# A change to a kernel

A Trainium2 kernel in raw Bass. Each change is traced through the code before it is run; then its result is given, and at the end why.

## The inputs

From the reference program:

~~~python
kernel_name = 'mk_adj_preln_d2_adj_256_968a5a'
_drawn_inputs = setup_inputs
def setup_inputs(seed: int = 0):
    np.random.seed(seed)
    _w = jnp.asarray
    def _rec_inputs():
        import jax
        import jax.numpy as jnp
        _gk = jax.random.key(seed)
        x = -0.0002928 + 1 * jax.random.normal(jax.random.fold_in(_gk, 1), (8, 2048, 256), jnp.float32)
        _w = (1.0 + jnp.arange(2048, dtype=jnp.float32)) ** -0.5
        _w = _w / _w.mean()
        _pij = jnp.clip(0.00195312 * _w[:, None] * _w[None, :], 0.0, 1.0)
        _a = jax.random.uniform(jax.random.fold_in(_gk, 2), (8, 2048, 2048)) < _pij
        adj = _a.astype(jnp.int32)
        return x, adj
    x, adj = _rec_inputs()
    def _L0_gnn_setup():
        import jax, jax.numpy as jnp
        import numpy as np
        NEG_INF = -1000000000.0
        SLOPE = 0.2
        key = jax.random.key(seed)
        k1, k2, k3, k4 = jax.random.split(key, 4)
        B, N, Fin, Fout = (16, 1024, 256, 256)
        h = jax.random.normal(k1, (B, N, Fin), dtype=jnp.float32)
        adj = jax.random.randint(k2, (B, N, N), 0, 2, dtype=jnp.int32)
        W = jax.random.normal(k3, (Fin, Fout), dtype=jnp.float32) * (1.0 / np.sqrt(Fin))
        a = jax.random.normal(k4, (2 * Fout,), dtype=jnp.float32) * (1.0 / np.sqrt(2 * Fout))
        return {'h': h, 'adj': adj, 'W': W, 'a': a}
    _L0_gnn_all = _L0_gnn_setup()
    _L0_gnn_in = {k: v for k, v in _L0_gnn_all.items() if k in ('W', 'a', )}
    del _L0_gnn_all
    def _L1_gnn_setup():
        import jax, jax.numpy as jnp
        import numpy as np
        IN_F = 256
        OUT_F = 256
        ALPHA = 0.2
        def _xavier(key, shape, gain=1.414):
            fan_in, fan_out = (shape[0], shape[1])
            limit = gain * np.sqrt(6.0 / (fan_in + fan_out))
            return jax.random.uniform(key, shape, jnp.float32, -limit, limit)
        key = jax.random.key(seed)
        k1, k2, k3, k4 = jax.random.split(key, 4)
        B, N = (8, 2048)
        h = jax.random.normal(k1, (B, N, IN_F), jnp.float32)
        adj = jax.random.randint(k2, (B, N, N), 0, 2, jnp.int32)
        W = _xavier(k3, (IN_F, OUT_F))
        a = _xavier(k4, (2 * OUT_F, 1))
        return {'h': h, 'adj': adj, 'W': W, 'a': a}
    _L1_gnn_all = _L1_gnn_setup()
    _L1_gnn_in = {k: v for k, v in _L1_gnn_all.items() if k in ('W', 'a', )}
    del _L1_gnn_all
    return {
        "x": x,
        "adj": adj,
        "L0_gnn_W": _L0_gnn_in["W"],
        "L0_gnn_a": _L0_gnn_in["a"],
        "L1_gnn_W": _L1_gnn_in["W"],
        "L1_gnn_a": _L1_gnn_in["a"],
    }
def setup_inputs(seed=0):
    import zlib
    import numpy as np
    out = dict(_drawn_inputs(seed))
    spreads = {}
    factors = {}
    for name, (base, spread) in spreads.items():
        noise = np.random.default_rng([zlib.crc32(name.encode()), seed]).standard_normal(out[name].shape)
        drawn = base * np.exp(spread * noise) if base else spread * noise
        out[name] = jnp.asarray(drawn.astype(out[name].dtype))
    for name, factor in factors.items():
        out[name] = (out[name] * factor).astype(out[name].dtype)
    return out
~~~

## The kernel

This version passes the check below. Parts that the changes do not touch are left out, as marked.

~~~python
from contextlib import ExitStack
import concourse.bass as bass
from concourse import mybir
from concourse.alu_op_type import AluOpType as ALU
F32 = mybir.dt.float32
F32R = mybir.dt.float32r
BF16 = mybir.dt.bfloat16
U8 = mybir.dt.uint8
ACT = mybir.ActivationFunctionType
AX = mybir.AxisListType.X
P = 128
SLOPE = 0.2
EPS = 1e-5
FLOOR = -80.0
class Phase:
    def __init__(self, p, odd, layer, graph, parity):
        self.p, self.odd, self.layer, self.graph, self.parity = p, odd, layer, graph, parity
        self.prev = self.next = None
        self.late_adj = None
        self.early_adj = None
def gat_kernel(nc, x, adj, w_l0, a_l0, w_l1, a_l1, out):
    B, N, F = x.shape
    T = N // P
    CH = 512
    NC = N // CH
    TC = CH // P
    NQ = T // 2
    STEPS = NC * NQ
    COLS = NC * T
    K2 = F // P
    FW = F + 2
    FV = F + 1
    XS = 4
    GS = 4
    NS = 2
    TILE_AT = {1 + (9 * t) // 8: t for t in range(T)}
    STEP_OF = {t: s for s, t in TILE_AT.items()}
    REDUCE_AT = STEP_OF[T - 1] + 3
    FACTOR_AT = REDUCE_AT + 1
    EXP_AT = FACTOR_AT + 2
    SPREAD_AT = EXP_AT + 1
    HIGH_AT = STEPS - NQ + 1
    REST_AT = HIGH_AT + 2
    assert 3 * NQ <= SPREAD_AT < STEPS and EXP_AT < HIGH_AT
    scratch = nc.dram_tensor("beta_rows", (T, P), F32).ap()
# ... lines 46 to 49 left out
    with ctx:
        def sb(name, shape, dt=F32):
            return ctx.enter_context(nc.sbuf_tensor(name, shape, dt))
        def pb(name, shape, dt=F32):
            return ctx.enter_context(nc.psum_tensor(name, shape, dt))
        def sem(name):
            return ctx.enter_context(nc.semaphore(name))
        adj_t = sb("adj_t", [P, 2, T, N], U8)
        adj_in = sb("adj_in", [P, NS, N], BF16)
        xres = sb("xres", [P, 2, T, F])
        x_in = sb("x_in", [P, XS, F])
# ... lines 61 to 63 left out
        v_hi = sb("v_hi", [P, T, FW], F32R)
        v_lo = sb("v_lo", [P, T, FW], F32R)
        beta_b = sb("beta_b", [P, N])
        g_full = sb("g_full", [P, GS, CH])
        g_hi = sb("g_hi", [P, GS, CH], F32R)
        g_lo = sb("g_lo", [P, GS, CH], F32R)
        wcat = sb("wcat", [P, 2, K2, FW])
        ident_f = sb("ident_f", [P, P])
        ident_b = sb("ident_b", [P, P], BF16)
        ones = sb("ones", [P, P])
        hmean_b = sb("hmean_b", [P, K2, P])
        wh_mean = sb("wh_mean", [P, 2, FV])
# ... lines 76 to 94 left out
        r_col = sb("r_col", [P, 2, T])
# ... lines 96 to 99 left out
        acc = [pb(f"acc{t}", [P, 512]) for t in range(TC)]
        ps_h = pb("ps_h", [P, K2, P + P])
        ps_w = pb("ps_w", [P, 512])
        ps_a = [pb(f"ps_a{h}", [P, NQ, P], BF16) for h in range(2)]
        setup_dma = sem("setup_dma")
        consts_made = sem("consts_made")
        wcat_made = sem("wcat_made")
# ... lines 107 to 138 left out
        v_lo_made = sem("v_lo_made")
        g_made = sem("g_made")
        g_hi_made = sem("g_hi_made")
        g_lo_made = sem("g_lo_made")
        col_done = sem("col_done")
        acc_done = sem("acc_done")
        acc_kept = sem("acc_kept")
        fix_steps = sem("fix_steps")
# ... lines 147 to 150 left out
        block = ctx.enter_context(nc.Block())
        def wait(eng, semaphore, value):
            if isinstance(value, int) and value <= 0:
                return
            eng.wait_ge(semaphore, value)
        def make(p, odd, layer, graph):
            return Phase(p, odd, layer, graph, graph % 2)
        def opening():
            a, b, c = make(0, 0, 0, 0), make(1, 1, 0, 1), make(2, 0, 1, 0)
            a.next, b.prev, b.next, c.prev = b, a, c, b
            a.early_adj, a.late_adj = 0, 1
            b.early_adj = 1
            return [a, b]
        def middle(r):
            a, b = make(2 * r, 0, 1, r - 1), make(2 * r + 1, 1, 0, r + 1)
            a.prev, a.next, b.prev = make(2 * r - 1, 1, 0, r), b, a
            b.next = make(2 * r + 2, 0, 1, r)
            a.late_adj, b.early_adj = r + 1, r + 1
            return [a, b]
        def closing():
            a, b = make(2 * B - 2, 0, 1, B - 2), make(2 * B - 1, 1, 1, B - 1)
            a.prev, a.next, b.prev = make(2 * B - 3, 1, 0, B - 1), b, a
            return [a, b]
        def program(eng, phase):
            for ph in opening():
                phase(ph)
            with eng.Fori(1, B - 1) as r:
                for ph in middle(r):
                    phase(ph)
            for ph in closing():
                phase(ph)
        def adj_jobs(ph, s):
            if ph.early_adj is not None and s < 16 and s % 2 == 0:
                return [(ph.early_adj, T // 2 + s // 2)]
            if ph.late_adj is not None and s >= 16 and s % 2 == 0:
                return [(ph.late_adj, (s - 16) // 2)]
            return []
        def before(ph, c):
            return (ph, c - 1) if c else (ph.prev, NC - 1)
        @block.sync
        def _(sp):
            for n, (w, a) in enumerate(((w_l0, a_l0), (w_l1, a_l1))):
                with nc.allow_non_contiguous_dma(reason="rows of W and both halves of a for all partitions"):
                    sp.dma_start(wcat[:, n, :, 0:F], w.rearrange("(k p) o -> p k o", p=P)).then_inc(setup_dma, 16)
                    sp.dma_start(g_full[:, n, :], a.partition_broadcast(P)).then_inc(setup_dma, 16)
            def x_tile(n, graph, t):
                j = 16 * n + t
                wait(sp, h_made, j - XS + 1)
                sp.dma_start(x_in[:, t % XS, :], x_rows[graph, :, t, :]).then_inc(x_loaded[t % XS], 16)
            def residual(graph, parity, c):
                if not (isinstance(graph, int) and graph < 2):
                    sp.wait_ge(out_stored[c], 16 * (graph - 1))
                    sp.wait_ge(out_made, 16 * (graph - 2) + 4 * c + 4)
                sp.dma_start(xres[:, parity, TC * c:TC * c + TC, :],
                             x_rows[graph, :, TC * c:TC * c + TC, :]).then_inc(res_loaded[c], 16)
            def store(graph, parity, c):
                sp.wait_ge(out_made, 16 * graph + 4 * c + 4)
                sp.dma_start(out_rows[graph, :, TC * c:TC * c + TC, :],
                             xres[:, parity, TC * c:TC * c + TC, :]).then_inc(out_stored[c], 16)
            def beta(n):
                sp.wait_ge(beta_kept, n + 1)
                sp.dma_start(scratch, beta_r[:, :]).then_inc(beta_stored, 16)
                sp.wait_ge(beta_stored, 16 * (n + 1))
                lot = 3 * TC
                sp.dma_start(beta_b[:, 0:lot * P],
                             scratch[0:lot, :].rearrange("t p -> (t p)").partition_broadcast(P)).then_inc(beta_in_012, 16)
            def beta_rest(n):
                wait(sp, g_made, COLS * n)
                lot = 3 * TC
                sp.dma_start(beta_b[:, lot * P:N],
                             scratch[lot:T, :].rearrange("t p -> (t p)").partition_broadcast(P)).then_inc(beta_in_3, 16)
            def phase(ph):
                nxt = ph.next
                if ph.layer == 0:
                    for c in range(NC - 1):
                        residual(ph.graph, ph.parity, c)
                if ph.prev is not None and ph.prev.layer == 1:
                    store(ph.prev.graph, ph.prev.parity, NC - 1)
                if ph.layer == 0:
                    residual(ph.graph, ph.parity, NC - 1)
                if nxt is not None and nxt.layer == 0:
                    for t in range(T):
                        x_tile(nxt.p, nxt.graph, t)
                if ph.layer == 1:
                    store(ph.graph, ph.parity, 0)
                if nxt is not None:
                    beta(nxt.p)
                if ph.layer == 1:
                    store(ph.graph, ph.parity, 1)
                    if nxt is None:
                        store(ph.graph, ph.parity, 2)
                if nxt is not None:
                    beta_rest(nxt.p)
                if ph.layer == 1 and nxt is not None:
                    store(ph.graph, ph.parity, 2)
# ... lines 246 to 254 left out
        def _(pool):
            def adj_load(graph, t):
                j = 16 * graph + t
                wait(pool, adj_turned, 2 * (j - NS) + 2)
                pool.dma_start(adj_in[:, t % NS, :], adj_rows[graph, t, :, :]).then_inc(adj_loaded[t % NS], 16)
            adj_load(0, 0)
            adj_load(0, 1)
            nc.gpsimd.memset(ones[:], 1.0)
            nc.gpsimd.memset(minus_half[:], -0.5)
            nc.gpsimd.memset(eps[:], EPS)
            nc.gpsimd.memset(zero[:], 0.0)
            nc.gpsimd.memset(ident_f[:], 0.0).then_inc(consts_made, 1)
            pool.wait_ge(consts_made, 1)
            nc.gpsimd.affine_select(out=ident_f[:], in_=ident_f[:], compare_op=ALU.not_equal, fill=1.0, base=0,
                                    pattern=[[-1, P]], channel_multiplier=1).then_inc(consts_made, 1)
            pool.wait_ge(consts_made, 2)
            nc.gpsimd.tensor_copy(ident_b[:], ident_f[:]).then_inc(consts_made, 1)
            pool.wait_ge(consts_made, 3)
            def tile_rstd(n, t):
                j, q = 16 * n + t, t % 8
                pool.wait_ge(moments_made, j + 1)
                wait(pool, h_made, j - 7)
                col = slice(q, q + 1)
                nc.gpsimd.tensor_tensor(vareps[:, col], moment[:, q, 1:2], eps[:], ALU.add).then_inc(rstd_steps, 1)
                pool.wait_ge(rstd_steps, 4 * j + 1)
                nc.gpsimd.tensor_tensor(rstd[:, col], vareps[:, col], minus_half[:], ALU.pow).then_inc(rstd_steps, 1)
                pool.wait_ge(rstd_steps, 4 * j + 2)
                nc.gpsimd.tensor_tensor(scaled[:, col], moment[:, q, 0:1], rstd[:, col],
                                        ALU.mult).then_inc(rstd_steps, 1)
                pool.wait_ge(rstd_steps, 4 * j + 3)
                nc.gpsimd.tensor_tensor(shift[:, col], zero[:], scaled[:, col], ALU.subtract).then_inc(rstd_steps, 1)
            def phase(ph):
                for s in range(STEPS):
                    for graph, t in adj_jobs(ph, s):
                        adj_load(graph, t)
                    if ph.next is not None and s in TILE_AT:
                        tile_rstd(ph.next.p, TILE_AT[s])
            for t in range(T):
                tile_rstd(0, t)
                if NS <= t + NS < T // 2:
                    adj_load(0, t + NS)
            program(pool, phase)
        @block.vector
        def _(dve):
            def edge_weights(ph, c, kt):
                k = COLS * ph.p + T * c + kt
                if kt == 0:
                    dve.wait_ge(adj_kept, 32 * ph.graph + 8 * c + 8)
                    dve.wait_ge(beta_in_012 if c < NC - 1 else beta_in_3, 16 * (ph.p + 1))
                    dve.wait_ge(factors_made, ph.p + 1)
                wait(dve, g_lo_made, k - GS + 1)
                nc.vector.scalar_tensor_tensor(
                    out=g_full[:, kt % GS, :], in0=beta_b[:, CH * c:CH * c + CH],
                    scalar=r_col[:, ph.odd, kt:kt + 1], in1=adj_t[:, ph.parity, kt, CH * c:CH * c + CH],
                    op0=ALU.max, op1=ALU.mult).then_inc(g_made, 1)
            def edge_weights_ahead(ph, s, i):
                if s + 1 < STEPS:
                    edge_weights(ph, (s + 1) // NQ, 2 * ((s + 1) % NQ) + i)
                elif ph.next is not None:
                    edge_weights(ph.next, 0, i)
            def edge_rest(ph, c, kt):
                k = COLS * ph.p + T * c + kt
                dve.wait_ge(g_hi_made, k + 1)
                wait(dve, col_done, k - GS + 1)
                nc.vector.tensor_tensor(g_lo[:, kt % GS, :], g_full[:, kt % GS, :],
                                        g_hi[:, kt % GS, :].bitcast(F32), ALU.subtract).then_inc(g_lo_made, 1)
            def rows_ready(ph, t):
                if ph.layer == 0:
                    dve.wait_ge(x_loaded[t % XS], 16 * (T // XS * ph.graph + t // XS + 1))
                else:
                    dve.wait_ge(x1_made, 16 * ph.graph + t + 1)
                wait(dve, rstd_steps, 4 * (16 * ph.p + t - 7))
            def tile_stats(ph, t):
                src = x_in[:, t % XS, :] if ph.layer == 0 else xres[:, ph.parity, t, :]
                nc.vector.bn_stats(stat[:, t % 8, :], src).then_inc(stats_made, 1)
            def stats_ready(ph, t):
                dve.wait_ge(stats_made, 16 * ph.p + t + 1)
            def tile_moments(t):
                nc.vector.bn_aggr(moment[:, t % 8, :], stat[:, t % 8, :]).then_inc(moments_made, 1)
            def reduce(n):
                dve.wait_ge(wh_kept, 16 * n + 16)
                nc.vector.tensor_reduce(out=htot[:], in_=hsum[:, :, :], axis=AX, op=ALU.add).then_inc(reduced, 1)
                nc.vector.tensor_reduce(out=fmax[:], in_=wh[:, :, F + 1], axis=AX, op=ALU.max).then_inc(reduced, 1)
            def top(n):
                dve.wait_ge(fmax_turned, n + 1)
                nc.vector.tensor_reduce(out=fmax_top[:], in_=ps_w[0:1, 0:P], axis=AX, op=ALU.max).then_inc(top_made, 1)
            def arguments(n):
                dve.wait_ge(top_spread, n + 1)
                nc.vector.tensor_copy(fmax_all[:], ps_w[:, P:P + 1]).then_inc(fmax_made, 1)
                dve.wait_ge(fmax_made, n + 1)
                nc.vector.tensor_scalar(f2_rel[:], wh[:, :, F + 1], fmax_all[:], FLOOR,
                                        ALU.subtract, ALU.max).then_inc(args_made, 1)
                nc.vector.tensor_scalar(f1_top[:], wh[:, :, F], fmax_all[:], 0.0,
                                        ALU.add, ALU.max).then_inc(args_made, 1)
                dve.wait_ge(args_made, 2 * n + 2)
                nc.vector.memset(wh[:, :, F:F + 1], 1.0).then_inc(one_made, 1)
            def values_rest(n, m):
                for kt in (2 * m, 2 * m + 1):
                    dve.wait_ge(v_hi_made, 16 * n + kt + 1)
                    nc.vector.scalar_tensor_tensor(
                        out=v_lo[:, kt, 0:FV], in0=wh[:, kt, 0:FV], scalar=v_col[:, kt:kt + 1],
                        in1=v_hi[:, kt, 0:FV].bitcast(F32), op0=ALU.mult, op1=ALU.subtract).then_inc(v_lo_made, 1)
            def chunk_end(ph, c, q):
# ... lines 358 to 381 left out
                if q in (5, 7) and ph.layer == 1:
                    lot = (q - 5, q - 4)
                    j = 16 * ph.graph + 4 * c
                    for t in lot:
                        dve.wait_ge(elu_parts, j + t + 1)
                        e = expy[:, t % 2, :]
                        nc.vector.scalar_tensor_tensor(out=e, in0=e, scalar=1.0, in1=acc_sb[:, t, 0:F],
                                                       op0=ALU.min, op1=ALU.add).then_inc(elu_half, 1)
                    for t in lot:
                        dve.wait_ge(elu_half, j + t + 1)
                        row = xres[:, ph.parity, TC * c + t, :]
                        nc.vector.scalar_tensor_tensor(out=row, in0=expy[:, t % 2, :], scalar=-1.0, in1=row,
                                                       op0=ALU.add, op1=ALU.add).then_inc(out_made, 1)
            def phase(ph):
                for s in range(STEPS):
                    c, q = s // NQ, s % NQ
                    has_tile = ph.next is not None and s + 1 in TILE_AT
                    if has_tile:
                        rows_ready(ph.next, TILE_AT[s + 1])
                    edge_weights_ahead(ph, s, 0)
                    if has_tile:
                        tile_stats(ph.next, TILE_AT[s + 1])
                    edge_rest(ph, c, 2 * q)
                    if has_tile:
                        stats_ready(ph.next, TILE_AT[s + 1])
                    edge_weights_ahead(ph, s, 1)
                    edge_rest(ph, c, 2 * q + 1)
                    if has_tile:
                        tile_moments(TILE_AT[s + 1])
                    late, at = before(ph, c)
                    if late is not None:
                        chunk_end(late, at, q)
                    if s < REST_AT + NQ - STEPS and ph.prev is not None:
                        values_rest(ph.p, STEPS - REST_AT + s)
                    if ph.next is not None:
                        if s == REDUCE_AT:
                            reduce(ph.next.p)
                        if s == FACTOR_AT:
                            top(ph.next.p)
                        if s == FACTOR_AT + 1:
                            arguments(ph.next.p)
                        if s >= REST_AT:
                            values_rest(ph.next.p, s - REST_AT)
            dve.wait_ge(setup_dma, 64)
            for n in range(2):
                for k in range(K2):
                    for i in range(2):
                        ins = nc.vector.tensor_tensor_reduce(
                            out=g_full[:, 2 + n, F * i:F * i + F], in0=wcat[:, n, k, 0:F],
                            in1=g_full[:, n, F * i:F * i + F], scale=1.0, scalar=0.0, op0=ALU.mult, op1=ALU.add,
                            accum_out=wcat[:, n, k, F + i:F + i + 1])
                        ins.then_inc(wcat_made, 1)
                        dve.wait_ge(wcat_made, 4 * n + 2 * k + i + 1)
            nc.vector.memset(v_hi[:, :, F + 1:F + 2].bitcast(F32), 1.0)
            nc.vector.memset(v_lo[:, :, F + 1:F + 2].bitcast(F32), 0.0)
            nc.vector.memset(wh_mean[:, :, F:F + 1], 1.0).then_inc(vconst_made, 1)
            dve.wait_ge(vconst_made, 1)
            first = opening()[0]
            for t in range(T):
                rows_ready(first, t)
                tile_stats(first, t)
                stats_ready(first, t)
                tile_moments(t)
            reduce(0)
            top(0)
            arguments(0)
# ... lines 448 to 456 left out
        def _(act):
            def adj_keep(graph, t):
                j = 16 * graph + t
                for h in range(2):
                    act.wait_ge(adj_turned, 2 * j + h + 1)
                    nc.scalar.activation(adj_t[:, graph % 2, NQ * h:NQ * h + NQ, P * t:P * t + P], ps_a[h][:, :, :],
                                         ACT.Copy).then_inc(adj_kept, 1)
            def tile_normalise(ph, t):
                j, q = 16 * ph.p + t, t % 8
                act.wait_ge(rstd_steps, 4 * j + 4)
                wait(act, h_turned, j - 1)
                src = x_in[:, t % XS, :] if ph.layer == 0 else xres[:, ph.parity, t, :]
                nc.scalar.activation(hrow[:, t % 2, :], src, ACT.Relu, bias=shift[:, q:q + 1],
                                     scale=rstd[:, q:q + 1]).then_inc(h_made, 1)
            def tile_columns(ph, t):
                j = 16 * ph.p + t
                act.wait_ge(h_turned, j + 1)
                wait(act, wh_done, j)
                if t == 0:
                    wait(act, reduced, 2 * ph.p)
                for k in range(K2):
                    ins = nc.scalar.activation(hcol[:, k, :], ps_h[:, k, 0:P], ACT.Copy,
                                               accum_out=hsum[:, k, t:t + 1])
                ins.then_inc(hcol_made, 1)
            def tile_keep(ph, t):
                j = 16 * ph.p + t
                act.wait_ge(wh_done, j + 1)
                wait(act, v_lo_made, j - 15)
                nc.scalar.activation(wh[:, t, :], ps_w[:, 0:FW], ACT.Copy).then_inc(wh_kept, 1)
            def factors(ph):
                n = ph.p
                act.wait_ge(args_made, 2 * n + 2)
                nc.scalar.activation(r_col[:, ph.odd, :], f2_rel[:], ACT.Exp, scale=1.0 - SLOPE)
                nc.scalar.activation(v_col[:], f2_rel[:], ACT.Exp, scale=SLOPE)
                nc.scalar.activation(beta_c[:], f1_top[:], ACT.Exp, scale=SLOPE - 1.0).then_inc(factors_made, 1)
                act.wait_ge(reduced, 2 * n + 2)
                for k in range(K2):
                    ins = nc.scalar.activation(hmean_b[:, k, :], ones[:], ACT.Copy, scale=htot[:, k:k + 1])
                ins.then_inc(hmean_made, 1)
            def spread(ph):
                n = ph.p
                act.wait_ge(beta_turned, n + 1)
                wait(act, beta_stored, 16 * n)
                nc.scalar.activation(beta_r[:], ps_w[0:T, 0:P], ACT.Copy).then_inc(beta_kept, 1)
                act.wait_ge(mean_done, n + 1)
                nc.scalar.activation(wh_mean[:, ph.odd, 0:F], ps_h[:, 0, 0:F], ACT.Copy,
                                     scale=1.0 / N).then_inc(mean_kept, 1)
            def values_high(n, m):
                act.wait_ge(one_made, n + 1)
                act.wait_ge(factors_made, n + 1)
                wait(act, col_done, COLS * (n - 1) + 3 * T + 2 * m + 2)
                for kt in (2 * m, 2 * m + 1):
                    nc.scalar.activation(v_hi[:, kt, 0:FV], wh[:, kt, 0:FV], ACT.Copy,
                                         scale=v_col[:, kt:kt + 1]).then_inc(v_hi_made, 1)
            def edge_high(ph, c, kt):
                k = COLS * ph.p + T * c + kt
                act.wait_ge(g_made, k + 1)
                wait(act, col_done, k - GS + 1)
                nc.scalar.activation(g_hi[:, kt % GS, :], g_full[:, kt % GS, :], ACT.Copy).then_inc(g_hi_made, 1)
            def edge_high_ahead(ph, s, i):
                if s + 1 < STEPS:
                    edge_high(ph, (s + 1) // NQ, 2 * ((s + 1) % NQ) + i)
                elif ph.next is not None:
                    edge_high(ph.next, 0, i)
            def acc_keep(ph, c):
                k = NC * ph.p + c
                late, at = before(ph, c)
                if late is not None:
                    act.wait_ge(out_made if late.layer else x1_made, 16 * late.graph + 4 * at + 4)
                for t in range(TC):
                    if t < TC - 1:
                        act.wait_ge(acc_done, 3 * k + t + 1)
                    else:
                        act.wait_ge(col_done, T * (k + 1))
                    nc.scalar.activation(acc_sb[:, t, :], acc[t][:, 0:FW], ACT.Copy).then_inc(acc_kept, 1)
            def elu(ph, c, q):
                k = NC * ph.p + c
                j = 16 * ph.graph + 4 * c
                act.wait_ge(fix_steps, 6 * k + 6)
                for t in (q - 3, q - 2):
                    if t >= 2:
                        act.wait_ge(out_made, j + t - 1)
                    nc.scalar.activation(expy[:, t % 2, :], acc_sb[:, t, 0:F], ACT.Exp, scale=rden[:, t:t + 1])
                    nc.scalar.activation(acc_sb[:, t, 0:F], acc_sb[:, t, 0:F], ACT.Relu,
                                         scale=rden[:, t:t + 1]).then_inc(elu_parts, 1)
            def phase(ph):
                for s in range(STEPS):
                    c, q = s // NQ, s % NQ
                    late, at = before(ph, c)
                    if q == 0 and late is not None:
                        acc_keep(late, at)
                    edge_high_ahead(ph, s, 0)
                    if ph.next is not None:
                        if s - 3 in TILE_AT:
                            tile_keep(ph.next, TILE_AT[s - 3])
                        if s - 2 in TILE_AT:
                            tile_columns(ph.next, TILE_AT[s - 2])
                    edge_high_ahead(ph, s, 1)
                    if ph.next is not None and s in TILE_AT:
                        tile_normalise(ph.next, TILE_AT[s])
                    if late is not None and late.layer == 1 and q in (3, 5):
                        elu(late, at, q)
                    for graph, t in adj_jobs(ph, s):
                        adj_keep(graph, t)
                    if s < HIGH_AT + NQ - STEPS and ph.prev is not None:
                        values_high(ph.p, STEPS - HIGH_AT + s)
                    if ph.next is not None:
                        if s == EXP_AT:
                            factors(ph.next)
                        if s == SPREAD_AT:
                            spread(ph.next)
                        if s >= HIGH_AT:
                            values_high(ph.next.p, s - HIGH_AT)
            first = opening()[0]
            for t in range(T):
                tile_normalise(first, t)
                tile_columns(first, t)
                tile_keep(first, t)
                if t < T // 2:
                    adj_keep(0, t)
            factors(first)
            spread(first)
            for m in range(NQ):
                values_high(0, m)
            for i in range(2):
                edge_high(first, 0, i)
            program(act, phase)
            last = closing()[1]
            acc_keep(last, NC - 1)
# ... lines 586 to 588 left out
        def _(pe):
            def adj_turn(graph, t, h):
                j = 16 * graph + t
                if h == 0:
                    pe.wait_ge(adj_loaded[t % NS], 16 * (8 * graph + t // 2 + 1))
                wait(pe, adj_kept, 2 * j + h - 1)
                for i in range(NQ):
                    kt = NQ * h + i
                    ins = nc.tensor.transpose(ps_a[h][:, i, :], adj_in[:, t % NS, P * kt:P * kt + P], ident_b[:])
                ins.then_inc(adj_turned, 1)
            def tile_turn(n, t):
                j = 16 * n + t
                pe.wait_ge(h_made, j + 1)
                wait(pe, hcol_made, j)
                if t == 0:
                    wait(pe, mean_kept, n)
                for k in range(K2):
                    ins = nc.tensor.transpose(ps_h[:, k, 0:P], hrow[:, t % 2, P * k:P * k + P], ident_f[:])
                ins.then_inc(h_turned, 1)
            def tile_project(ph, t):
                n = ph.p
                j = 16 * n + t
                pe.wait_ge(hcol_made, j + 1)
                wait(pe, wh_kept, j)
                if t == 0:
                    wait(pe, beta_kept, n)
                for k in range(K2):
                    ins = nc.tensor.matmul(ps_w[:, 0:FW], hcol[:, k, :], wcat[:, ph.layer, k, :],
                                           start=(k == 0), stop=(k == K2 - 1))
                ins.then_inc(wh_done, 1)
            def maximum_turn(n):
                pe.wait_ge(reduced, 2 * n + 2)
                nc.tensor.transpose(ps_w[0:1, 0:P], fmax[:], ident_f[:]).then_inc(fmax_turned, 1)
            def maximum_spread(n):
                pe.wait_ge(top_made, n + 1)
                nc.tensor.matmul(ps_w[:, P:P + 1], ones[0:1, :], fmax_top[:], start=True,
                                 stop=True).then_inc(top_spread, 1)
            def spread(ph):
                n = ph.p
                pe.wait_ge(factors_made, n + 1)
                pe.wait_ge(wh_kept, 16 * n + 16)
                nc.tensor.transpose(ps_w[0:T, 0:P], beta_c[:], ident_f[:]).then_inc(beta_turned, 1)
                pe.wait_ge(hmean_made, n + 1)
                for k in range(K2):
                    ins = nc.tensor.matmul(ps_h[:, 0, 0:F], hmean_b[:, k, :], wcat[:, ph.layer, k, 0:F],
                                           start=(k == 0), stop=(k == K2 - 1))
                ins.then_inc(mean_done, 1)
            def attend(ph, c, kt):
                k = COLS * ph.p + T * c + kt
                pe.wait_ge(g_lo_made, k + 1)
                if c == 0:
                    pe.wait_ge(v_lo_made, 16 * ph.p + kt + 1)
                for t in range(TC):
                    if kt == 0:
                        wait(pe, acc_kept, 4 * (NC * ph.p + c) + t - 3)
                    hi = g_hi[:, kt % GS, P * t:P * t + P]
                    lo = g_lo[:, kt % GS, P * t:P * t + P]
                    nc.tensor.matmul(acc[t][:, 0:FW], hi, v_hi[:, kt, :], start=(kt == 0), stop=False)
                    nc.tensor.matmul(acc[t][:, 0:FW], hi, v_lo[:, kt, :], start=False, stop=False)
                    ins = nc.tensor.matmul(acc[t][:, 0:FW], lo, v_hi[:, kt, :], start=False, stop=(kt == T - 1))
                    if kt == T - 1 and t < TC - 1:
                        ins.then_inc(acc_done, 1)
                ins.then_inc(col_done, 1)
            def phase(ph):
                for s in range(STEPS):
                    c, q = s // NQ, s % NQ
                    for i in range(2):
                        attend(ph, c, 2 * q + i)
                        for graph, t in adj_jobs(ph, s):
                            adj_turn(graph, t, i)
                    if ph.next is not None and s - 2 in TILE_AT:
                        tile_project(ph.next, TILE_AT[s - 2])
                    if ph.next is not None and s - 1 in TILE_AT:
                        tile_turn(ph.next.p, TILE_AT[s - 1])
                    if ph.next is not None:
                        if s == REDUCE_AT:
                            maximum_turn(ph.next.p)
                        if s == FACTOR_AT:
                            maximum_spread(ph.next.p)
                        if s == EXP_AT:
                            spread(ph.next)
            pe.wait_ge(consts_made, 3)
            pe.wait_ge(wcat_made, 8)
            pe.wait_ge(vconst_made, 1)
            first = opening()[0]
            for t in range(T):
                tile_turn(0, t)
                tile_project(first, t)
                if t < T // 2:
                    adj_turn(0, t, 0)
                    adj_turn(0, t, 1)
            maximum_turn(0)
            maximum_spread(0)
            spread(first)
            program(pe, phase)
_INS = ["x", "adj", "L0_gnn_W", "L0_gnn_a", "L1_gnn_W", "L1_gnn_a"]
def kernel(**inputs):
# ... lines 686 to 690 left out
    for name in _INS:
# ... lines 692 to 695 left out
        args.append(nc.dram_tensor(f"in_{name}", a.shape, mybir.dt.from_np(a.dtype), kind="ExternalInput").ap())
    shape = arrays["in_x"].shape
    args.append(nc.dram_tensor("out_x", shape, F32, kind="ExternalOutput").ap())
# ... lines 699 to 702 left out
~~~

## The check

Each version is built for the chip and then run in the instruction-level simulator with its race detector on. The run must end, and the outputs must be finite and agree with the reference within bounds. A version can fail by a data race, a semaphore race, a deadlock, NaN or inf, wrong values, a read of memory that it has not written, or a refusal by the build. The simulator fills memory that was never written with NaN and refuses most reads of bytes that still belong to an earlier tile. The race detector takes semaphore waits and drains, with what follows from them, as order. Queue order serves between TensorE's matmuls and transposes, except in the row-tile case below; on another engine it does not order a compute instruction's write after an earlier compute instruction's read, whatever the distance. It also counts as data races, when nothing orders them, two engines on one PSUM bank and 32-partition quadrant, reads included; two matmuls from different row tiles of one tiling mode into one bank and quadrant; and two Pool instructions in which different Q7 cores both read or both write the same 16 partitions, the cores being counted from each operand's start partition. A wait on an engine's compute instruction covers its earlier compute instructions. Most reads of SBUF or PSUM bytes last written under another tensor's name are refused, padding included.

## Change 1, to the kernel above

~~~diff
--- before.py
+++ after.py
@@ -6,6 +6,7 @@
 F32R = mybir.dt.float32r
 BF16 = mybir.dt.bfloat16
 U8 = mybir.dt.uint8
+U16 = mybir.dt.uint16
 ACT = mybir.ActivationFunctionType
 AX = mybir.AxisListType.X
 P = 128
@@ -18,6 +19,7 @@
         self.prev = self.next = None
         self.late_adj = None
         self.early_adj = None
+        self.first = isinstance(p, int) and p == 0
 def gat_kernel(nc, x, adj, w_l0, a_l0, w_l1, a_l1, out):
     B, N, F = x.shape
     T = N // P
@@ -31,7 +33,7 @@
     FW = F + 2
     FV = F + 1
     XS = 4
-    GS = 4
+    GS = 2
     NS = 2
     TILE_AT = {1 + (9 * t) // 8: t for t in range(T)}
     STEP_OF = {t: s for s, t in TILE_AT.items()}
@@ -54,7 +56,7 @@
             return ctx.enter_context(nc.psum_tensor(name, shape, dt))
         def sem(name):
             return ctx.enter_context(nc.semaphore(name))
-        adj_t = sb("adj_t", [P, 2, T, N], U8)
+        adj_t = sb("adj_t", [P, 2, NQ, N], U16)
         adj_in = sb("adj_in", [P, NS, N], BF16)
         xres = sb("xres", [P, 2, T, F])
         x_in = sb("x_in", [P, XS, F])
@@ -64,12 +66,12 @@
         v_hi = sb("v_hi", [P, T, FW], F32R)
         v_lo = sb("v_lo", [P, T, FW], F32R)
         beta_b = sb("beta_b", [P, N])
-        g_full = sb("g_full", [P, GS, CH])
-        g_hi = sb("g_hi", [P, GS, CH], F32R)
-        g_lo = sb("g_lo", [P, GS, CH], F32R)
+        g_full = sb("g_full", [P, GS, 2, CH])
+        g_hi = sb("g_hi", [P, GS, 2, CH], F32R)
+        g_lo = sb("g_lo", [P, GS, 2, CH], F32R)
         wcat = sb("wcat", [P, 2, K2, FW])
         ident_f = sb("ident_f", [P, P])
-        ident_b = sb("ident_b", [P, P], BF16)
+        ident_b = sb("ident_b", [P, 2, P], BF16)
         ones = sb("ones", [P, P])
         hmean_b = sb("hmean_b", [P, K2, P])
         wh_mean = sb("wh_mean", [P, 2, FV])
@@ -100,7 +102,7 @@
         acc = [pb(f"acc{t}", [P, 512]) for t in range(TC)]
         ps_h = pb("ps_h", [P, K2, P + P])
         ps_w = pb("ps_w", [P, 512])
-        ps_a = [pb(f"ps_a{h}", [P, NQ, P], BF16) for h in range(2)]
+        ps_a = [pb(f"ps_a{h}", [P, NQ // 2, P]) for h in range(2)]
         setup_dma = sem("setup_dma")
         consts_made = sem("consts_made")
         wcat_made = sem("wcat_made")
@@ -140,7 +142,7 @@
         g_made = sem("g_made")
         g_hi_made = sem("g_hi_made")
         g_lo_made = sem("g_lo_made")
-        col_done = sem("col_done")
+        pair_done = sem("pair_done")
         acc_done = sem("acc_done")
         acc_kept = sem("acc_kept")
         fix_steps = sem("fix_steps")
@@ -158,7 +160,7 @@
         def opening():
             a, b, c = make(0, 0, 0, 0), make(1, 1, 0, 1), make(2, 0, 1, 0)
             a.next, b.prev, b.next, c.prev = b, a, c, b
-            a.early_adj, a.late_adj = 0, 1
+            a.late_adj = 1
             b.early_adj = 1
             return [a, b]
         def middle(r):
@@ -180,6 +182,8 @@
             for ph in closing():
                 phase(ph)
         def adj_jobs(ph, s):
+            if ph.first and s < T - TC:
+                return [(0, TC + s)]
             if ph.early_adj is not None and s < 16 and s % 2 == 0:
                 return [(ph.early_adj, T // 2 + s // 2)]
             if ph.late_adj is not None and s >= 16 and s % 2 == 0:
@@ -192,7 +196,7 @@
             for n, (w, a) in enumerate(((w_l0, a_l0), (w_l1, a_l1))):
                 with nc.allow_non_contiguous_dma(reason="rows of W and both halves of a for all partitions"):
                     sp.dma_start(wcat[:, n, :, 0:F], w.rearrange("(k p) o -> p k o", p=P)).then_inc(setup_dma, 16)
-                    sp.dma_start(g_full[:, n, :], a.partition_broadcast(P)).then_inc(setup_dma, 16)
+                    sp.dma_start(g_full[:, 0, n, :], a.partition_broadcast(P)).then_inc(setup_dma, 16)
             def x_tile(n, graph, t):
                 j = 16 * n + t
                 wait(sp, h_made, j - XS + 1)
@@ -268,8 +272,9 @@
             nc.gpsimd.affine_select(out=ident_f[:], in_=ident_f[:], compare_op=ALU.not_equal, fill=1.0, base=0,
                                     pattern=[[-1, P]], channel_multiplier=1).then_inc(consts_made, 1)
             pool.wait_ge(consts_made, 2)
-            nc.gpsimd.tensor_copy(ident_b[:], ident_f[:]).then_inc(consts_made, 1)
-            pool.wait_ge(consts_made, 3)
+            nc.gpsimd.tensor_copy(ident_b[:, 0, :], ident_f[:]).then_inc(consts_made, 1)
+            nc.gpsimd.tensor_scalar(ident_b[:, 1, :], ident_f[:], 256.0, None, ALU.mult).then_inc(consts_made, 1)
+            pool.wait_ge(consts_made, 4)
             def tile_rstd(n, t):
                 j, q = 16 * n + t, t % 8
                 pool.wait_ge(moments_made, j + 1)
@@ -291,33 +296,34 @@
                         tile_rstd(ph.next.p, TILE_AT[s])
             for t in range(T):
                 tile_rstd(0, t)
-                if NS <= t + NS < T // 2:
+                if t + NS < TC:
                     adj_load(0, t + NS)
             program(pool, phase)
         @block.vector
         def _(dve):
             def edge_weights(ph, c, kt):
-                k = COLS * ph.p + T * c + kt
+                m, i = kt // 2, kt % 2
                 if kt == 0:
                     dve.wait_ge(adj_kept, 32 * ph.graph + 8 * c + 8)
                     dve.wait_ge(beta_in_012 if c < NC - 1 else beta_in_3, 16 * (ph.p + 1))
                     dve.wait_ge(factors_made, ph.p + 1)
-                wait(dve, g_lo_made, k - GS + 1)
+                if i == 0:
+                    wait(dve, g_lo_made, STEPS * ph.p + NQ * c + m - GS + 1)
+                byte = adj_t[:, ph.parity, m, CH * c:CH * c + CH].bitcast(U8)[:, i:2 * CH:2]
                 nc.vector.scalar_tensor_tensor(
-                    out=g_full[:, kt % GS, :], in0=beta_b[:, CH * c:CH * c + CH],
-                    scalar=r_col[:, ph.odd, kt:kt + 1], in1=adj_t[:, ph.parity, kt, CH * c:CH * c + CH],
-                    op0=ALU.max, op1=ALU.mult).then_inc(g_made, 1)
+                    out=g_full[:, m % GS, i, :], in0=beta_b[:, CH * c:CH * c + CH],
+                    scalar=r_col[:, ph.odd, kt:kt + 1], in1=byte, op0=ALU.max, op1=ALU.mult).then_inc(g_made, 1)
             def edge_weights_ahead(ph, s, i):
                 if s + 1 < STEPS:
                     edge_weights(ph, (s + 1) // NQ, 2 * ((s + 1) % NQ) + i)
                 elif ph.next is not None:
                     edge_weights(ph.next, 0, i)
-            def edge_rest(ph, c, kt):
-                k = COLS * ph.p + T * c + kt
+            def edge_rest(ph, s):
+                k = STEPS * ph.p + s
                 dve.wait_ge(g_hi_made, k + 1)
-                wait(dve, col_done, k - GS + 1)
-                nc.vector.tensor_tensor(g_lo[:, kt % GS, :], g_full[:, kt % GS, :],
-                                        g_hi[:, kt % GS, :].bitcast(F32), ALU.subtract).then_inc(g_lo_made, 1)
+                wait(dve, pair_done, k - GS + 1)
+                nc.vector.tensor_tensor(g_lo[:, s % GS, :, :], g_full[:, s % GS, :, :],
+                                        g_hi[:, s % GS, :, :].bitcast(F32), ALU.subtract).then_inc(g_lo_made, 1)
             def rows_ready(ph, t):
                 if ph.layer == 0:
                     dve.wait_ge(x_loaded[t % XS], 16 * (T // XS * ph.graph + t // XS + 1))
@@ -401,11 +407,10 @@
                     edge_weights_ahead(ph, s, 0)
                     if has_tile:
                         tile_stats(ph.next, TILE_AT[s + 1])
-                    edge_rest(ph, c, 2 * q)
+                    edge_weights_ahead(ph, s, 1)
                     if has_tile:
                         stats_ready(ph.next, TILE_AT[s + 1])
-                    edge_weights_ahead(ph, s, 1)
-                    edge_rest(ph, c, 2 * q + 1)
+                    edge_rest(ph, s)
                     if has_tile:
                         tile_moments(TILE_AT[s + 1])
                     late, at = before(ph, c)
@@ -427,8 +432,8 @@
                 for k in range(K2):
                     for i in range(2):
                         ins = nc.vector.tensor_tensor_reduce(
-                            out=g_full[:, 2 + n, F * i:F * i + F], in0=wcat[:, n, k, 0:F],
-                            in1=g_full[:, n, F * i:F * i + F], scale=1.0, scalar=0.0, op0=ALU.mult, op1=ALU.add,
+                            out=g_full[:, 1, n, F * i:F * i + F], in0=wcat[:, n, k, 0:F],
+                            in1=g_full[:, 0, n, F * i:F * i + F], scale=1.0, scalar=0.0, op0=ALU.mult, op1=ALU.add,
                             accum_out=wcat[:, n, k, F + i:F + i + 1])
                         ins.then_inc(wcat_made, 1)
                         dve.wait_ge(wcat_made, 4 * n + 2 * k + i + 1)
@@ -437,11 +442,13 @@
             nc.vector.memset(wh_mean[:, :, F:F + 1], 1.0).then_inc(vconst_made, 1)
             dve.wait_ge(vconst_made, 1)
             first = opening()[0]
-            for t in range(T):
-                rows_ready(first, t)
-                tile_stats(first, t)
-                stats_ready(first, t)
-                tile_moments(t)
+            for t in range(T + 1):
+                if t < T:
+                    rows_ready(first, t)
+                    tile_stats(first, t)
+                if t:
+                    stats_ready(first, t - 1)
+                    tile_moments(t - 1)
             reduce(0)
             top(0)
             arguments(0)
@@ -459,7 +466,8 @@
                 j = 16 * graph + t
                 for h in range(2):
                     act.wait_ge(adj_turned, 2 * j + h + 1)
-                    nc.scalar.activation(adj_t[:, graph % 2, NQ * h:NQ * h + NQ, P * t:P * t + P], ps_a[h][:, :, :],
+                    nc.scalar.activation(adj_t[:, graph % 2, NQ // 2 * h:NQ // 2 * (h + 1), P * t:P * t + P],
+                                         ps_a[h][:, :, :],
                                          ACT.Copy).then_inc(adj_kept, 1)
             def tile_normalise(ph, t):
                 j, q = 16 * ph.p + t, t % 8
@@ -504,20 +512,20 @@
             def values_high(n, m):
                 act.wait_ge(one_made, n + 1)
                 act.wait_ge(factors_made, n + 1)
-                wait(act, col_done, COLS * (n - 1) + 3 * T + 2 * m + 2)
+                wait(act, pair_done, STEPS * (n - 1) + 3 * NQ + m + 1)
                 for kt in (2 * m, 2 * m + 1):
                     nc.scalar.activation(v_hi[:, kt, 0:FV], wh[:, kt, 0:FV], ACT.Copy,
                                          scale=v_col[:, kt:kt + 1]).then_inc(v_hi_made, 1)
-            def edge_high(ph, c, kt):
-                k = COLS * ph.p + T * c + kt
-                act.wait_ge(g_made, k + 1)
-                wait(act, col_done, k - GS + 1)
-                nc.scalar.activation(g_hi[:, kt % GS, :], g_full[:, kt % GS, :], ACT.Copy).then_inc(g_hi_made, 1)
-            def edge_high_ahead(ph, s, i):
+            def edge_high(ph, s):
+                k = STEPS * ph.p + s
+                act.wait_ge(g_made, 2 * k + 2)
+                wait(act, pair_done, k - GS + 1)
+                nc.scalar.activation(g_hi[:, s % GS, :, :], g_full[:, s % GS, :, :], ACT.Copy).then_inc(g_hi_made, 1)
+            def edge_high_ahead(ph, s):
                 if s + 1 < STEPS:
-                    edge_high(ph, (s + 1) // NQ, 2 * ((s + 1) % NQ) + i)
+                    edge_high(ph, s + 1)
                 elif ph.next is not None:
-                    edge_high(ph.next, 0, i)
+                    edge_high(ph.next, 0)
             def acc_keep(ph, c):
                 k = NC * ph.p + c
                 late, at = before(ph, c)
@@ -527,7 +535,7 @@
                     if t < TC - 1:
                         act.wait_ge(acc_done, 3 * k + t + 1)
                     else:
-                        act.wait_ge(col_done, T * (k + 1))
+                        act.wait_ge(pair_done, NQ * (k + 1))
                     nc.scalar.activation(acc_sb[:, t, :], acc[t][:, 0:FW], ACT.Copy).then_inc(acc_kept, 1)
             def elu(ph, c, q):
                 k = NC * ph.p + c
@@ -545,13 +553,12 @@
                     late, at = before(ph, c)
                     if q == 0 and late is not None:
                         acc_keep(late, at)
-                    edge_high_ahead(ph, s, 0)
                     if ph.next is not None:
                         if s - 3 in TILE_AT:
                             tile_keep(ph.next, TILE_AT[s - 3])
                         if s - 2 in TILE_AT:
                             tile_columns(ph.next, TILE_AT[s - 2])
-                    edge_high_ahead(ph, s, 1)
+                    edge_high_ahead(ph, s)
                     if ph.next is not None and s in TILE_AT:
                         tile_normalise(ph.next, TILE_AT[s])
                     if late is not None and late.layer == 1 and q in (3, 5):
@@ -568,18 +575,20 @@
                         if s >= HIGH_AT:
                             values_high(ph.next.p, s - HIGH_AT)
             first = opening()[0]
-            for t in range(T):
-                tile_normalise(first, t)
-                tile_columns(first, t)
-                tile_keep(first, t)
-                if t < T // 2:
-                    adj_keep(0, t)
+            for t in range(T + 2):
+                if t < T:
+                    tile_normalise(first, t)
+                if 1 <= t <= T:
+                    tile_columns(first, t - 1)
+                if t >= 2:
+                    tile_keep(first, t - 2)
+                if t % 4 == 3:
+                    adj_keep(0, t // 4)
             factors(first)
             spread(first)
             for m in range(NQ):
                 values_high(0, m)
-            for i in range(2):
-                edge_high(first, 0, i)
+            edge_high(first, 0)
             program(act, phase)
             last = closing()[1]
             acc_keep(last, NC - 1)
@@ -592,9 +601,11 @@
                 if h == 0:
                     pe.wait_ge(adj_loaded[t % NS], 16 * (8 * graph + t // 2 + 1))
                 wait(pe, adj_kept, 2 * j + h - 1)
-                for i in range(NQ):
-                    kt = NQ * h + i
-                    ins = nc.tensor.transpose(ps_a[h][:, i, :], adj_in[:, t % NS, P * kt:P * kt + P], ident_b[:])
+                for m in range(NQ // 2):
+                    for i in range(2):
+                        kt = NQ * h + 2 * m + i
+                        ins = nc.tensor.matmul(ps_a[h][:, m, :], adj_in[:, t % NS, P * kt:P * kt + P],
+                                               ident_b[:, i, :], start=(i == 0), stop=(i == 1))
                 ins.then_inc(adj_turned, 1)
             def tile_turn(n, t):
                 j = 16 * n + t
@@ -633,27 +644,29 @@
                     ins = nc.tensor.matmul(ps_h[:, 0, 0:F], hmean_b[:, k, :], wcat[:, ph.layer, k, 0:F],
                                            start=(k == 0), stop=(k == K2 - 1))
                 ins.then_inc(mean_done, 1)
-            def attend(ph, c, kt):
-                k = COLS * ph.p + T * c + kt
-                pe.wait_ge(g_lo_made, k + 1)
-                if c == 0:
-                    pe.wait_ge(v_lo_made, 16 * ph.p + kt + 1)
+            def attend(ph, s, i):
+                c, q = s // NQ, s % NQ
+                kt = 2 * q + i
+                if i == 0:
+                    pe.wait_ge(g_lo_made, STEPS * ph.p + s + 1)
+                    if c == 0:
+                        pe.wait_ge(v_lo_made, 16 * ph.p + kt + 2)
                 for t in range(TC):
                     if kt == 0:
                         wait(pe, acc_kept, 4 * (NC * ph.p + c) + t - 3)
-                    hi = g_hi[:, kt % GS, P * t:P * t + P]
-                    lo = g_lo[:, kt % GS, P * t:P * t + P]
+                    hi = g_hi[:, q % GS, i, P * t:P * t + P]
+                    lo = g_lo[:, q % GS, i, P * t:P * t + P]
                     nc.tensor.matmul(acc[t][:, 0:FW], hi, v_hi[:, kt, :], start=(kt == 0), stop=False)
                     nc.tensor.matmul(acc[t][:, 0:FW], hi, v_lo[:, kt, :], start=False, stop=False)
                     ins = nc.tensor.matmul(acc[t][:, 0:FW], lo, v_hi[:, kt, :], start=False, stop=(kt == T - 1))
                     if kt == T - 1 and t < TC - 1:
                         ins.then_inc(acc_done, 1)
-                ins.then_inc(col_done, 1)
+                if i == 1:
+                    ins.then_inc(pair_done, 1)
             def phase(ph):
                 for s in range(STEPS):
-                    c, q = s // NQ, s % NQ
                     for i in range(2):
-                        attend(ph, c, 2 * q + i)
+                        attend(ph, s, i)
                         for graph, t in adj_jobs(ph, s):
                             adj_turn(graph, t, i)
                     if ph.next is not None and s - 2 in TILE_AT:
@@ -667,16 +680,19 @@
                             maximum_spread(ph.next.p)
                         if s == EXP_AT:
                             spread(ph.next)
-            pe.wait_ge(consts_made, 3)
-            pe.wait_ge(wcat_made, 8)
+            pe.wait_ge(consts_made, 4)
+            first = opening()[0]
+            for t in range(T + 1):
+                if t < T:
+                    tile_turn(0, t)
+                if t == 1:
+                    pe.wait_ge(wcat_made, 8)
+                if t:
+                    tile_project(first, t - 1)
+                if t % 4 == 3:
+                    adj_turn(0, t // 4, 0)
+                    adj_turn(0, t // 4, 1)
             pe.wait_ge(vconst_made, 1)
-            first = opening()[0]
-            for t in range(T):
-                tile_turn(0, t)
-                tile_project(first, t)
-                if t < T // 2:
-                    adj_turn(0, t, 0)
-                    adj_turn(0, t, 1)
             maximum_turn(0)
             maximum_spread(0)
             spread(first)
~~~

### Trace

1. The diff in order.
- `U16` is a new name. `Phase.first` is true only where `p` is the int 0.
- `GS` goes from 4 to 2. `adj_t` becomes `[P, 2, NQ, N]` U16. `g_full`, `g_hi` and `g_lo` become `[P, GS, 2, CH]`. `ident_b` gains a second plane.
- `ps_a` becomes F32 `[P, NQ // 2, P]`. `col_done` becomes `pair_done`.
- `a.early_adj` goes from `opening`. `adj_jobs` gives phase 0 tiles 4..15 at steps 0..11.
- The halves of `a` land in `g_full[:, 0, n, :]`, and the setup products in `g_full[:, 1, n, ...]`.
- Pool makes the 256-scaled identity, so `consts_made` ends at 4. Its opening loop loads adjacency only while `t + NS < TC`.
- Vector: edge weights read a byte plane, `edge_rest` works per pair, and the opening statistics are skewed by one tile.
- Scalar: adjacency is kept as words, `edge_high` works per pair, and the opening is skewed with `adj_keep(0, t // 4)` at `t % 4 == 3`.
- Tensor: adjacency is turned by pairs of matmuls, `attend` works per pair, and the opening is skewed with `adj_turn(0, t // 4, ...)` at `t % 4 == 3`.

2. Sizes. `adj_t` was 2·16·2048 = 65536 bytes and is now 2·8·2048·2 = 65536. Each g buffer stays at 2048 elements per partition, and `ident_b` grows by 256 bytes. `ps_a[h]` is 4·128·4 = 2048 bytes, one bank as before. With four `acc`, `ps_h` and `ps_w` that makes eight banks. Space closes.

3. Does the packing give the right bytes? For each m, `start=(i == 0)` writes the even block's transpose, and i = 1 adds 256 times the odd block's. The values 0, 1, 256 and 257 are exact. The next m's start clears the bank's bits but not its data, as the Trainium skill's PSUM page states, and the earlier m is already complete. The U16 word has the even block in byte 0 and the odd block in byte 1. `[:, i:2 * CH:2]` takes 512 bytes for i = 0 and 512 for i = 1. With h = 1, rows 4..7 hold kt 8..15. This closes on values. The bitcast follows an index that depends on `r` in the loop; no printed line shows a fault there.

4. New operands. The Pool `tensor_scalar` reads `ident_f` in SBUF after `consts_made` reaches 2, and writes a plane other than the copy's. Both start at partition 0, so each core keeps its own partitions. The tensor queue waits for 4, so both planes are written before use. This closes.

5. Do two pair slots reuse safely? Pair k in `edge_weights` waits for `g_lo_made >= k - 1`, so pair k−2, the earlier holder of the slot, has been read. For k = 2 the wait is 1; for k = 9 (c = 1, m = 1) it is 8; for k = 31 it is 30. i = 1 follows i = 0 behind that same wait. `edge_high` waits for `g_made >= 2k + 2` and `pair_done >= k - 1`; `edge_rest` waits for `g_hi_made >= k + 1` and the same `pair_done`. At step s the vector queue asks for `g_lo_made >= s` before pair s+1, and step s−1 gave it. No cycle arises here.

6. Other counts. `g_made` still grows by 64 a phase, so `beta_rest` with `COLS * n` agrees. `values_high` waits for 32(n−1) + 24 + m + 1, which is pair 24 + m complete, the last reader of rows 2m and 2m + 1. `acc_keep` waits for `NQ * (k + 1)`, the last pair of the chunk. These close.

7. Adjacency of graph 0 inside phase 0. Chunk 1 is needed at vector step 7 and wants `adj_kept` 16, so tiles 4..7, which are jobs of steps 0..3. Chunk 3 is needed at step 23 and wants tiles up to 15, the last being the job of step 11. This closes, provided the opening completes tiles 0..3.

8. Does the opening complete them? Pool's loop is `tile_rstd(0, t)` followed by `if t + NS < TC: adj_load(0, t + NS)`. At t = 0 it runs `tile_rstd(0, 0)`, which leaves `rstd_steps` at 4, and then `adj_load(0, 2)`. There j = 2 and `wait(pool, adj_turned, 2 * (j - NS) + 2)` asks for `adj_turned >= 2`. The value is positive, so the wait is issued, and `tile_rstd(0, 1)` stands behind it in Pool's stream.

9. Who raises `adj_turned` to 2? Only `adj_turn`, once for each half. In the tensor opening, tile 0 is turned under `if t % 4 == 3`, first at t = 3. Before that the queue issues `tile_turn(0, 0)`, then at t = 1 `tile_turn(0, 1)`, which holds at `pe.wait_ge(h_made, j + 1)`, that is `h_made >= 2`.

10. Who raises `h_made` to 2? `tile_normalise(first, 1)` on the scalar queue, which first runs `act.wait_ge(rstd_steps, 4 * j + 4)` with j = 1, that is 8. `rstd_steps` goes from 4 to 8 only through Pool's `tile_rstd(0, 1)`.

11. The ring is therefore: Pool holds at `adj_turned >= 2`; tensor holds at `h_made >= 2` before its t = 3 turn; scalar holds at `rstd_steps >= 8`; and that count comes from Pool behind its own wait. Could another increment break it? `rstd_steps` is raised only in `tile_rstd`, `h_made` only in `tile_normalise`, and `adj_turned` only in `adj_turn`, as far as the printed lines show. Could Pool run past the wait? The stream is in order, and the wait precedes `tile_rstd(0, 1)`. In the earlier version tile 0 was turned at t = 0, right after `tile_project(first, 0)`, which needed only tile 0's statistics, so the load of tile 2 could proceed. The ring holds on every schedule.

12. Does anything fail before the ring? The setup products read `g_full[:, 0, n]` after `setup_dma` 64 and write slot 1. The first `tile_project` would come after `wcat_made` 8, and `vconst_made` is awaited later, before the first use of those constants. The skewed statistics write slot 1 of `stat` while slot 0 is aggregated after `stats_made`. No race shows in this short stretch.

13. Left-out lines (`chunk_end`, part of `kernel`, the queue heads) do not touch the ring as far as the printed code goes. The pair scheme itself is consistent. The certain fault is the opening, where Pool's load of adjacency tile 2 waits for a turn that has moved behind statistics Pool has yet to finish. The forecast is a deadlock in the prologue, with a small chance that the build refuses the new byte view first.

Verdict before the run: it deadlocks (chance of passing: 3 in 100).

### Result

The version deadlocked.

~~~text
DeadlockException: Deadlock detected!
simulate(): machine quiescent with 16 timeline(s) still parked — deadlock:
  Core 0: ACT waits for PL, PL waits for PE, PE waits for ACT.
  The program has branches, so an instruction said to be still to come may never run.
  Core 0: ACT is stuck at I-5763 (Activation, kernel.py:477): rstd_steps (Sem122) is 4 and must be >= 8. PL I-462 (TensorTensor, kernel.py:283) would add 1, but comes 1 instruction after I-460, where PL is stuck; 379 more instructions would add to it.
  Core 0: PL is stuck at I-460 (DMACopy, kernel.py:2
~~~

## Trying a fix

Steps 8 to 11 found it: ACT I-5763 is `tile_normalise(first, 1)`, short of `rstd_steps` 8; PL I-460, its line number cut, fits the load of tile 2. Load 3 repeats the slip. Each load must follow the statistics that its turn, at `t % 4 == 3`, needs.

~~~diff
--- before.py
+++ after.py
@@ -297,6 +297,6 @@
             for t in range(T):
                 tile_rstd(0, t)
-                if t + NS < TC:
-                    adj_load(0, t + NS)
+                if t % 4 == 3 and t // 4 + NS < TC:
+                    adj_load(0, t // 4 + NS)
             program(pool, phase)
         @block.vector
~~~

Load 2 now follows `tile_rstd(0, 3)` and load 3 follows `tile_rstd(0, 7)`, so turns 0 and 1 have their statistics before Pool waits for `adj_turned` 2 and 4. Tensor wants loads 2 and 3 only at t = 11 and 15. Phase 0 still starts with tile 4 and the slot counts agree. The remaining risk is a race or wrong value in the pair scheme, which the deadlock hid; by the trace it is small. Chance of passing: 88 in 100.

The patched version passed the check.

The run confirms that the moved loads break the ring, and that the pair scheme the deadlock hid passes; the patched version was not run on a chip. The patch cures the fault by placing both loads where the turns that they wait for, those of tiles 0 and 1, can come, and gives up no part of the change. Pool still waits for the turn of tile 0 before `tile_rstd(0, 4)`, and for that of tile 1 before `tile_rstd(0, 8)`.

## Why change 1 failed

The rule comes from the code: a wait holds whatever follows it in its engine's stream. The passing kernel had nearly the same load condition, but each opening turn stood in the trip whose statistics Pool had already issued, so the wait could end. The Trainium skill's hang page lists unsatisfiable semaphore waits as a cause of hangs, so a chip would hang too (not run).

The trace in hindsight. The forecast was right, and steps 8 to 11 decided it. Step 3 left the byte view of `adj_t` under a loop-dependent index open, and step 13 kept a small chance of refusal; the failing run reached simulation and the patched version passed with that view, so the doubt is settled for this check. Step 13 sets aside the left-out lines; the message shows that they supplied no escape. The pass also fits the slot and count checks of steps 5 to 7, which the repair leaves untouched. Steps 8 to 11 follow the load of tile 2 only; the load of tile 3 had the same fault, and the patched line moves both.

To carry over. When a change moves an instruction later in its stream, as a skewed prologue does, check each wait in the other streams that the instruction ends: it must not depend, directly or through other streams, on work that the waiting stream issues only after that wait.
